# PSUM bank placement and cross-engine ordering of the layer-2 per-tile pipeline (transposed features, logits, tail)

A Trainium2 kernel in raw Bass, reviewed for correctness before it was run.

## The reference

~~~python
import numpy as np
import jax
import jax.numpy as jnp
def _softmax(x, axis=-1):
    return jax.nn.softmax(x, axis=axis)
def _gelu(x):
    return jax.nn.gelu(x, approximate=True)
def _silu(x):
    return jax.nn.silu(x)
def _sigmoid(x):
    return jax.nn.sigmoid(x)
def _layernorm(x, axis=-1, eps=1e-05):
    m = jnp.mean(x, axis=axis, keepdims=True)
    v = jnp.var(x, axis=axis, keepdims=True)
    return (x - m) / jnp.sqrt(v + eps)
def _scatter_add(tgt, idx, src, axis=0):
    return tgt.at[idx].add(src)
def _segment_sum(src, seg, n):
    return jax.ops.segment_sum(src, seg, n)
kernel_name = 'mk_gps_d1_gnn_r8_c18a45'
def setup_inputs(seed: int=0):
    np.random.seed(seed)
    _w = jnp.asarray
    def _rec_inputs():
        import jax
        import jax.numpy as jnp
        _gk = jax.random.key(seed)
        x = -0.0003713 + 1 * jax.random.normal(jax.random.fold_in(_gk, 1), (6250, 256), jnp.float32)
        src = jax.random.randint(jax.random.fold_in(_gk, 2), (100000,), 0, 6250, jnp.int32)
        dst = jnp.minimum((6250 * jax.random.uniform(jax.random.fold_in(_gk, 3), (100000,)) ** 2.0).astype(jnp.int32), 49999)
        _o = jnp.argsort(dst, stable=True)
        src = src[_o]
        dst = dst[_o]
        return (x, src, dst)
    x, src, dst = _rec_inputs()
    def _L0_gnn_setup():
        import jax, jax.numpy as jnp
        import numpy as np
        N_NODES = 6250
        N_EDGES = 100000
        IN_FEATS = 256
        HIDDEN = 256
        def _sage_conv(x, src, dst, Wl, bl, Wr):
            msg = x[src]
            agg = jax.ops.segment_sum(msg, dst, num_segments=N_NODES)
            cnt = jax.ops.segment_sum(jnp.ones((src.shape[0],), dtype=x.dtype), dst, num_segments=N_NODES)
            mean = agg / jnp.maximum(cnt, 1.0)[:, None]
            return mean @ Wl.T + bl + x @ Wr.T
        key = jax.random.key(seed)
        ks = jax.random.split(key, 8)
        x = jax.random.normal(ks[0], (N_NODES, IN_FEATS), dtype=jnp.float32)
        edge_index = jax.random.randint(ks[1], (2, N_EDGES), 0, N_NODES, dtype=jnp.int32)
        s = 1.0 / np.sqrt(IN_FEATS)
        W1l = jax.random.uniform(ks[2], (HIDDEN, IN_FEATS), minval=-s, maxval=s, dtype=jnp.float32)
        b1 = jax.random.uniform(ks[3], (HIDDEN,), minval=-s, maxval=s, dtype=jnp.float32)
        W1r = jax.random.uniform(ks[4], (HIDDEN, IN_FEATS), minval=-s, maxval=s, dtype=jnp.float32)
        s2 = 1.0 / np.sqrt(HIDDEN)
        W2l = jax.random.uniform(ks[5], (HIDDEN, HIDDEN), minval=-s2, maxval=s2, dtype=jnp.float32)
        b2 = jax.random.uniform(ks[6], (HIDDEN,), minval=-s2, maxval=s2, dtype=jnp.float32)
        W2r = jax.random.uniform(ks[7], (HIDDEN, HIDDEN), minval=-s2, maxval=s2, dtype=jnp.float32)
        return {'x': x, 'edge_index': edge_index, 'W1l': W1l, 'b1': b1, 'W1r': W1r, 'W2l': W2l, 'b2': b2, 'W2r': W2r}
    _L0_gnn_all = _L0_gnn_setup()
    _L0_gnn_in = {k: v for k, v in _L0_gnn_all.items() if k in ('W1l', 'b1', 'W1r', 'W2l', 'b2', 'W2r')}
    del _L0_gnn_all
    def _L0_mix_setup():
        import jax, jax.numpy as jnp
        import numpy as np
        N, F, C, H = (32, 512, 256, 8)
        D = C // H
        EPS_ATTN = 1e-06
        EPS_LN = 1e-05
        def layer_norm(x, g, b):
            mu = jnp.mean(x, axis=-1, keepdims=True)
            var = jnp.var(x, axis=-1, keepdims=True)
            return (x - mu) * jax.lax.rsqrt(var + EPS_LN) * g + b
        key = jax.random.key(seed)
        ks = jax.random.split(key, 8)
        s = 1.0 / np.sqrt(C)
        return {'x': jax.random.normal(ks[0], (N, F, C), jnp.float32), 'Wqkv': jax.random.uniform(ks[1], (3 * C, C), jnp.float32, -s, s), 'ln1_g': jnp.ones((C,), jnp.float32), 'ln1_b': jnp.zeros((C,), jnp.float32), 'W1': jax.random.uniform(ks[2], (C, C), jnp.float32, -s, s), 'b1': jax.random.uniform(ks[3], (C,), jnp.float32, -s, s), 'W2': jax.random.uniform(ks[4], (C, C), jnp.float32, -s, s), 'b2': jax.random.uniform(ks[5], (C,), jnp.float32, -s, s), 'ln2_g': jnp.ones((C,), jnp.float32), 'ln2_b': jnp.zeros((C,), jnp.float32)}
    _L0_mix_all = _L0_mix_setup()
    _L0_mix_in = {k: v for k, v in _L0_mix_all.items() if k in ('Wqkv', 'ln1_g', 'ln1_b', 'W1', 'b1', 'W2', 'b2', 'ln2_g', 'ln2_b')}
    del _L0_mix_all
    def _L0_ffn_setup():
        import jax, jax.numpy as jnp
        import numpy as np
        C = 256
        HID = 1024
        E = 8
        TEMP = 1.0
        key = jax.random.key(seed)
        ks = jax.random.split(key, 7)
        x = jax.random.normal(ks[0], (8, 2048, C), dtype=jnp.float32)
        W1 = jax.random.normal(ks[1], (C, HID), dtype=jnp.float32) * 0.02
        b1 = jnp.zeros((HID,), dtype=jnp.float32)
        Wg = jax.random.normal(ks[2], (HID, E), dtype=jnp.float32) * 0.02
        bg = jnp.zeros((E,), dtype=jnp.float32)
        Wd = jax.random.normal(ks[3], (E, HID, C), dtype=jnp.float32) * 0.02
        bd = jnp.zeros((E, C), dtype=jnp.float32)
        return {'x': x, 'W1': W1, 'b1': b1, 'Wg': Wg, 'bg': bg, 'Wd': Wd, 'bd': bd}
    _L0_ffn_all = _L0_ffn_setup()
    _L0_ffn_in = {k: v for k, v in _L0_ffn_all.items() if k in ('W1', 'b1', 'Wg', 'bg', 'Wd', 'bd')}
    del _L0_ffn_all
    return {'x': x, 'src': src, 'dst': dst, 'L0_gnn_W1l': _L0_gnn_in['W1l'], 'L0_gnn_b1': _L0_gnn_in['b1'], 'L0_gnn_W1r': _L0_gnn_in['W1r'], 'L0_gnn_W2l': _L0_gnn_in['W2l'], 'L0_gnn_b2': _L0_gnn_in['b2'], 'L0_gnn_W2r': _L0_gnn_in['W2r'], 'L0_mix_Wqkv': _L0_mix_in['Wqkv'], 'L0_mix_ln1_g': _L0_mix_in['ln1_g'], 'L0_mix_ln1_b': _L0_mix_in['ln1_b'], 'L0_mix_W1': _L0_mix_in['W1'], 'L0_mix_b1': _L0_mix_in['b1'], 'L0_mix_W2': _L0_mix_in['W2'], 'L0_mix_b2': _L0_mix_in['b2'], 'L0_mix_ln2_g': _L0_mix_in['ln2_g'], 'L0_mix_ln2_b': _L0_mix_in['ln2_b'], 'L0_ffn_W1': _L0_ffn_in['W1'], 'L0_ffn_b1': _L0_ffn_in['b1'], 'L0_ffn_Wg': _L0_ffn_in['Wg'], 'L0_ffn_bg': _L0_ffn_in['bg'], 'L0_ffn_Wd': _L0_ffn_in['Wd'], 'L0_ffn_bd': _L0_ffn_in['bd']}
def reference(x, src, dst, L0_gnn_W1l, L0_gnn_b1, L0_gnn_W1r, L0_gnn_W2l, L0_gnn_b2, L0_gnn_W2r, L0_mix_Wqkv, L0_mix_ln1_g, L0_mix_ln1_b, L0_mix_W1, L0_mix_b1, L0_mix_W2, L0_mix_b2, L0_mix_ln2_g, L0_mix_ln2_b, L0_ffn_W1, L0_ffn_b1, L0_ffn_Wg, L0_ffn_bg, L0_ffn_Wd, L0_ffn_bd):
    import jax
    import jax.numpy as jnp
    def _L0_gnn_ref(x, edge_index, W1l, b1, W1r, W2l, b2, W2r):
        import jax, jax.numpy as jnp
        import numpy as np
        N_NODES = 6250
        N_EDGES = 100000
        IN_FEATS = 256
        HIDDEN = 256
        def _sage_conv(x, src, dst, Wl, bl, Wr):
            msg = x[src]
            agg = jax.ops.segment_sum(msg, dst, num_segments=N_NODES)
            cnt = jax.ops.segment_sum(jnp.ones((src.shape[0],), dtype=x.dtype), dst, num_segments=N_NODES)
            mean = agg / jnp.maximum(cnt, 1.0)[:, None]
            return mean @ Wl.T + bl + x @ Wr.T
        src, dst = (edge_index[0], edge_index[1])
        h = jax.nn.relu(_sage_conv(x, src, dst, W1l, b1, W1r))
        out = _sage_conv(h, src, dst, W2l, b2, W2r)
        return out
    def _L0_mix_ref(x, Wqkv, ln1_g, ln1_b, W1, b1, W2, b2, ln2_g, ln2_b):
        import jax, jax.numpy as jnp
        import numpy as np
        N, F, C, H = (32, 512, 256, 8)
        D = C // H
        EPS_ATTN = 1e-06
        EPS_LN = 1e-05
        def layer_norm(x, g, b):
            mu = jnp.mean(x, axis=-1, keepdims=True)
            var = jnp.var(x, axis=-1, keepdims=True)
            return (x - mu) * jax.lax.rsqrt(var + EPS_LN) * g + b
        n, f, c = x.shape
        qkv = jnp.einsum('nfc,oc->nfo', x, Wqkv)
        q, k, v = jnp.split(qkv, 3, axis=-1)
        q = q.reshape(n, f, H, D)
        k = k.reshape(n, f, H, D)
        v = v.reshape(n, f, H, D)
        q = jax.nn.elu(q) + 1.0
        k = jax.nn.elu(k) + 1.0
        kv = jnp.einsum('nshd,nshm->nhmd', k, v)
        ksum = jnp.sum(k, axis=1)
        z = 1.0 / (jnp.einsum('nlhd,nhd->nlh', q, ksum) + EPS_ATTN)
        t = jnp.einsum('nlhd,nhmd,nlh->nlhm', q, kv, z)
        t = t.reshape(n, f, c)
        x1 = layer_norm(t + x, ln1_g, ln1_b)
        h = jax.nn.gelu(jnp.einsum('nfc,oc->nfo', x1, W1) + b1, approximate=False)
        y = jnp.einsum('nfc,oc->nfo', h, W2) + b2
        return layer_norm(y + x1, ln2_g, ln2_b)
    def _L0_ffn_ref(x, W1, b1, Wg, bg, Wd, bd):
        import jax, jax.numpy as jnp
        import numpy as np
        C = 256
        HID = 1024
        E = 8
        TEMP = 1.0
        orig_shape = x.shape
        xf = x.reshape(-1, orig_shape[-1])
        H = jax.nn.gelu(xf @ W1 + b1, approximate=False)
        probs = jax.nn.softmax((H @ Wg + bg) / TEMP, axis=-1)
        assign = jnp.argmax(probs, axis=-1)
        out = jnp.zeros_like(xf)
        for e in range(Wd.shape[0]):
            y = H @ Wd[e] + bd[e]
            sel = (assign == e)[:, None]
            out = out + jnp.where(sel, probs[:, e:e + 1] * y, 0.0)
        return out.reshape(orig_shape)
    edge_index = jnp.stack([src, dst])
    xn = _layernorm(x, axis=-1)
    x = x + _L0_gnn_ref(xn, edge_index, L0_gnn_W1l, L0_gnn_b1, L0_gnn_W1r, L0_gnn_W2l, L0_gnn_b2, L0_gnn_W2r) + _L0_mix_ref(xn[None], L0_mix_Wqkv, L0_mix_ln1_g, L0_mix_ln1_b, L0_mix_W1, L0_mix_b1, L0_mix_W2, L0_mix_b2, L0_mix_ln2_g, L0_mix_ln2_b)[0]
    x = x + _L0_ffn_ref(_layernorm(x, axis=-1)[None], L0_ffn_W1, L0_ffn_b1, L0_ffn_Wg, L0_ffn_bg, L0_ffn_Wd, L0_ffn_bd)[0]
    return x
_drawn_inputs = setup_inputs
def setup_inputs(seed=0):
    import zlib
    import numpy as np
    out = dict(_drawn_inputs(seed))
    spreads = {'L0_mix_ln1_g': (1.0, 0.2),
     'L0_mix_ln1_b': (0.0, 0.1),
     'L0_mix_ln2_g': (1.0, 0.2),
     'L0_mix_ln2_b': (0.0, 0.1),
     'L0_ffn_b1': (0.0, 0.8),
     'L0_ffn_bg': (0.0, 0.784),
     'L0_ffn_bd': (0.0, 0.8)}
    factors = {'L0_gnn_b1': 6.922,
     'L0_gnn_b2': 3.1,
     'L0_mix_Wqkv': 8.0,
     'L0_mix_b1': 8.0,
     'L0_mix_b2': 3.258,
     'L0_ffn_W1': 5.435,
     'L0_ffn_Wg': 5.781,
     'L0_ffn_Wd': 6.593}
    for name, (base, spread) in spreads.items():
        noise = np.random.default_rng([zlib.crc32(name.encode()), seed]).standard_normal(out[name].shape)
        drawn = base * np.exp(spread * noise) if base else spread * noise
        out[name] = jnp.asarray(drawn.astype(out[name].dtype))
    for name, factor in factors.items():
        out[name] = (out[name] * factor).astype(out[name].dtype)
    return out
~~~

## The kernel before

This version failed with a data race:

~~~text
PsumBankConflict: PSUM bank conflict (core 0): PE WRITE(bank2) and the earlier Activation READ(bank2) both use PSUM bank 2, partitions 0-31, and nothing orders them: the earlier instruction is Activation instruction #1034 and engine PE is only synchronized with Activation instructions through #1032. Two engines may not access one 2048-byte PSUM bank within the same 32-partition quadrant at the same time, reads included and whether or not their bytes overlap (here partitions 0-127 on Activation and 0-127 on PE): the bank is one single-ported RAM per partition and the hardware does not arbitrate. On trn2 the NEFF runs to completion and NRT reports TRAINIUM_NC_ERROR_TYPE_PSUM_COLLISION (NRT_EXEC_COMPLETED_WITH_ERR, code 1004), a colliding read can return corrupted data and a colliding Activation or DVE write is mostly dropped; measured for every pairing of a PE write, an Activation read or write and a DVE read or write in one block, clean across quadrants and across banks. Order the two with a semaphore wait, or put them on different banks. (neuron-cc's scheduler fences such pairs, in a pass concourse does not run; Tile serializes the accesses to each PSUM bank.)
Prior Instruction I-6667 : ACT Activation wait:S[pe_tr2]>=R[Activation_tmp_6664] out=[dt.float32@mT_set:[[256, 128], [1, 256]]] in=[dt.float32@bank2_set:[[512, 128], [1, 256]], 0, 1, 0] func=ActivationFunctionType.Copy  update:S[a_meanT2]++1
[cut]
~~~

Parts that the change does not touch are left out, as marked.

~~~python
from contextlib import ExitStack
import concourse.bass as bass
import concourse.mybir as mybir
F32, F16, BF16, I32 = mybir.dt.float32, mybir.dt.float16, mybir.dt.bfloat16, mybir.dt.int32
ALU, ACT, AX = mybir.AluOpType, mybir.ActivationFunctionType, mybir.AxisListType
P = 128
N, C, EDGES = 6250, 256, 100000
CH = C // P
TILES = -(-N // P)
LAST_ROWS = N - (TILES - 1) * P
SC = 4
SUPER = EDGES // (SC * P) + 2
PAD_NODE = TILES * P - 1
ITEMS = SUPER + TILES - 1
RING = 4
HEADS, HD = 8, 32
HID, NE = 1024, 8
HJ = HID // P
SLOTS = (N + NE * (P - 1)) // P
EPS_LN, EPS_ATTN = 1e-5, 1e-6
ITEMS_A, ITEMS_B, ITEMS_2 = 2, 3, 5
NS = ITEMS_2
NO_ROW = 1 << 20
SPLIT_AT = 3
RB_SLOTS = 8
OB_SLOTS = 4
HROW = HID + C
assert SLOTS % RB_SLOTS == 0 and RB_SLOTS % OB_SLOTS == 0
OPENED = 16
assert ITEMS == TILES * (ITEMS_A + ITEMS_B) == TILES * ITEMS_2
GROUP = 7
assert TILES % GROUP == 0
HALVES = [(0, 4), (4, GROUP)]
STORED = [(0, 2), (2, 4), (4, GROUP)]
# ... lines 35 to 59 left out
def build(nc, x, srcL, dstL, dst_tail, w, out):
    with ExitStack() as ctx:
        def sb(name, shape, dt=F32):
            return ctx.enter_context(nc.sbuf_tensor(name, shape, dt))
        def sem(name):
            return ctx.enter_context(nc.semaphore(name))
        def dram(name, shape, dt=F32):
            return nc.dram_tensor(name, shape, dt, kind="Internal").ap()
# ... lines 68 to 75 left out
        G = sb("G", [P, RING, SC, 2 * C], F16)
        S = sb("S", [P, NS, SC, P], F16)
# ... lines 78 to 89 left out
        RC = sb("RC", [P, TILES])
# ... lines 91 to 97 left out
        HL = sb("HL", [P, 2 * C], F16)
# ... lines 99 to 102 left out
        BIAS = 3 * C + HID + NE
# ... lines 104 to 142 left out
        HT = abuf[:, 0:4, :].rearrange("p a b -> p (a b)").rearrange("p (j t) -> p j t", j=HJ)
        Hb = mbuf[:, 0:HID]
        HT2 = mbuf[:, HID:2 * HID].rearrange("p (j t) -> p j t", j=HJ)
        x1T = sb("x1T", [P, CH, P])
        m_s, m_t = (sb(n, [P, C]) for n in ("m_s", "m_t"))
        Gf = G.rearrange("p a b c -> p (a b c)").bitcast(F32)
        xhl = G.rearrange("p a b c -> p (a b) c")[:, 0:GROUP, :]
# ... lines 150 to 152 left out
        LG = sb("LG", [P, TILES, NE])
# ... lines 154 to 172 left out
        OL = Gf[:, 0:GROUP * P].rearrange("p (t r) -> p t r", r=P)
        RH = Gf[:, GROUP * P:GROUP * (P + 3 * SLOTS)].rearrange("p (t k s) -> p t k s", k=3, s=SLOTS)
        node_g, node_s = sb("node_g", [P, SLOTS], I32), sb("node_s", [P, SLOTS], I32)
        prob_s, place = sb("prob_s", [P, SLOTS]), sb("place", [P, SLOTS])
        RB = res.rearrange("p a c -> p (a c)")[:, 0:RB_SLOTS * HROW].rearrange("p (t c) -> p t c", c=HROW)
        o_sb = Gf[:, 0:OB_SLOTS * C].rearrange("p (t c) -> p t c", c=C)
        pb = [ctx.enter_context(nc.psum_tensor(f"bank{i}", [P, 512], F32)) for i in range(8)]
        AGG, CNT, FT, FO, B4, B5, B6, B7 = pb
        FH = FT[:, C:2 * C]
        FR = B7
# ... lines 183 to 198 left out
        VN = Line(sem("v_norm"), ["xn"])
        VL = Line(sem("v_low"), ["lo"])
        AN = Line(sem("a_norm"), ["hi"])
        AXN = Line(sem("a_xnT"), ["xnT"], credit=1)
        PN = Line(sem("pe_norm"), ["tr"], credit=1)
        VI = Line(sem("v_item"), ["S"])
        PI = Line(sem("pe_item"), ["sum"], credit=NS)
# ... lines 206 to 210 left out
        VR1 = Line(sem("v_res1"), ["res"], credit=4)
        AX1 = Line(sem("a_xT1"), ["xT"])
        AR1 = Line(sem("a_relu1"), ["relu"], credit=2)
        PT1 = Line(sem("pe_tr1"), ["tr1"])
# ... lines 215 to 218 left out
        VX2 = Line(sem("v_x2"), ["x2"] + ln_names("G") + ["xf"])
        VL2 = Line(sem("v_lg2"), ["lg"], credit=4)
        PT2 = Line(sem("pe_tr2"), ["tr1"])
        PO2 = Line(sem("pe_o2"), ["o"])
        PX2 = Line(sem("pe_x2"), ["tr"], credit=2)
        PG2 = Line(sem("pe_hid2"), ["h0", "h1"])
        PQ2 = Line(sem("pe_hidT2"), ["t0", "t1"], credit=1)
        PL2 = Line(sem("pe_lg2"), ["lg"], credit=3)
        AT2 = Line(sem("a_x2T"), ["xT"])
        AG2 = Line(sem("a_hid2"), ["g0", "g1"], credit=1)
        AH2 = Line(sem("a_hidT2"), ["e0", "e1"], credit=1)
        AXA = Line(sem("a_xTA"), ["xT"])
        AMA = Line(sem("a_mixa"), ["ek", "rk", "v", "eq", "rq"], credit=1)
        VMA = Line(sem("v_mixa"), ["one", "k", "q"], credit=1)
        PMA = Line(sem("pe_mixa"), ["kv", "q"], credit=1)
        PAC = Line(sem("pe_acc"), ["acc"], credit=1)
        v_kv = Line(sem("v_kv"), [f"s{i}" for i in range(20)])
        PMt = Line(sem("pe_att"), ["t"])
        PMB = Line(sem("pe_mlp"), ["tr", "w1", "w2"], credit=1)
        AS2 = Line(sem("a_s2"), ["s2"], credit=2)
        AMB = Line(sem("a_mlp"), ["x1T0", "x1T1", "gl0", "gl1"])
        VD = Line(sem("v_ln"), ["st2", "ag2", "den", "rc", "tz", "s", "st1", "ag1"] + chain_names("")
# ... lines 241 to 243 left out
        VP = Line(sem("v_perm"), [x + h for h in "01" for x in ("row", "tile", "node", "prob")])
        PP = Line(sem("pe_perm"), ["sum0", "sum1"])
# ... lines 246 to 248 left out
        VT = Line(sem("v_tailT"), ["e1"], credit=2)
        VO = Line(sem("v_out"), ["o"], credit=2)
        AT = Line(sem("a_tailT"), ["e0"], credit=2)
        PT = Line(sem("pe_tailT"), ["t0", "t1"])
        PY = Line(sem("pe_y"), ["y"], credit=2)
# ... lines 254 to 303 left out
        def _(e):
# ... lines 305 to 371 left out
            EVERY = SUPER // RING // NE
# ... lines 373 to 386 left out
        def _(e):
# ... lines 388 to 393 left out
            for layer in range(2):
                table = (xh_d, hh_d)[layer]
                if layer == 0:
                    for u in range(len(STORED)):
                        e.wait_ge(d_xst[u], OPENED + 32 * (TILES // GROUP))
                    PN.wait(e, "tr", TILES - 1)
                    e.wait_ge(d_edges, 32)
                    e.wait_ge(s_tab, 1)
# ... lines 402 to 442 left out
        def _(e):
# ... lines 444 to 448 left out
            e.sem_inc(PI.sem, PI.credit)
            for l in (AXN, PN, VB1, AH1, VR1, AR1, VL2, PX2, PL2, PQ2, AG2, AH2, AMA, VMA, PMA, PAC, PMB, AS2, VD, VO, VT, AT, PY):
                e.sem_inc(l.sem, l.credit)
            e.wait_ge(p_const, 5)
# ... lines 453 to 595 left out
            for h in range(CH):
                acc = B6[:, h * (P + 1):(h + 1) * (P + 1)]
                for q in range(P // HD):
                    a = slice(q * HD, (q + 1) * HD)
# ... lines 600 to 614 left out
            def to_stats(i, first, second, items):
# ... lines 616 to 631 left out
                step("tz", at(lambda: e.tensor_tensor(
                    m_t.rearrange("p (h q m) -> p h q m", h=CH, m=HD), blocks[:, :, 0:P].rearrange("p h (q m) -> p h q m", m=HD),
                    zd.rearrange("p (h q) -> p h q", h=CH).unsqueeze(3).to_broadcast([P, CH, P // HD, HD]), ALU.mult)))
                after("tz")
                if first:
                    e.wait_ge(d_lx, i * 16 + 16)
                step("s", at(lambda: e.tensor_tensor(m_s[:], m_t[:], xnS, ALU.add)))
                after("s")
                step("st1", at(lambda: e.bn_stats(lnt[:, 16:22], m_s[:])))
# ... lines 641 to 650 left out
            def from_stats(i, first, second, meanwhile=lambda: None):
# ... lines 652 to 654 left out
                if first and not isinstance(i, int) or i == 1:
                    PMB.wait(e, "tr", i, 1)
                step("n1", at(lambda: e.tensor_scalar(m_x1, m_s[:], lnt[:, 0:1], lnt[:, 6:7], ALU.subtract, ALU.mult)))
                if not (first and second):
                    after("n1")
                step("n2", mo(lambda: e.scalar_tensor_tensor(m_t[:], m_o, lnt[:, 2:3], lng2, ALU.subtract, ALU.mult)))
                got = meanwhile()
                after("n2")
                step("res", mo(lambda: e.scalar_tensor_tensor(res_tile(i - 2), m_t[:], lnt[:, 7:8], res_tile(i - 2),
                                                              ALU.mult, ALU.add)))
                return got
# ... lines 666 to 682 left out
            def finish2(t, g):
# ... lines 684 to 686 left out
                def x2(t):
# ... lines 688 to 691 left out
                    layer_norm(e, VX2, t, "G", res_tile(t))
                    PX2.wait(e, "tr", t, 1)
                    VX2.done(e.tensor_scalar(m_t[:], res_tile(t), lnt[:, 0:1], lnt[:, 6:7], ALU.subtract, ALU.mult), "xf")
                def logits(t):
                    PL2.wait(e, "lg", t)
                    VL2.done(e.tensor_copy(LG[:, bass.ds(t, 1), :].rearrange("p a e -> p (a e)"), B6[:, 0:NE]), "lg")
                part(e, t, 0, mean_of)
                part(e, t, 1, x2)
# ... lines 700 to 715 left out
            for t in range(TILES, TILES + 3):
                finish2(t, None)
            VL2.wait(e, "lg", TILES - 1)
            VX2.wait(e, "x2", TILES - 1)
            n_rt = [0]
# ... lines 721 to 789 left out
            PP.wait(e, "sum1", TILES // GROUP - 1)
            nodes, probs, there = (FT[:, k * SLOTS:(k + 1) * SLOTS] for k in range(3))
            rt(e.tensor_copy(node_g[:], nodes))
            rt(e.tensor_scalar(place[:], there, -float(NO_ROW), float(NO_ROW), ALU.mult, ALU.add))
# ... lines 794 to 801 left out
            def result(i, u, turn):
                PY.wait(e, "y", i)
                if turn is not None:
                    e.wait_ge(d_out[u % OB_SLOTS], turn)
                    hold(e, "DVE")
                VO.done(e.scalar_tensor_tensor(o_sb[:, u % OB_SLOTS, :], (B6, FT)[u % 2][:, 0:C],
                                               prob_s[:, bass.ds(i, 1)], RB[:, u, HID:HROW], ALU.mult, ALU.add), "o")
            per = 16 * (RB_SLOTS // OB_SLOTS)
            for first, jj in turns(e, SLOTS // RB_SLOTS):
                for u in range(RB_SLOTS):
                    i = jj * RB_SLOTS + u
                    evacuate(i, u)
                    if u > 0:
                        v = u - 1
                        if v >= OB_SLOTS:
                            result(i - 1, v, jj * per + 16 * (v // OB_SLOTS))
                        else:
                            result(i - 1, v, None if first else jj * per)
                    elif not first:
                        result(i - 1, RB_SLOTS - 1, jj * per - 16)
            result(SLOTS - 1, RB_SLOTS - 1, 16 * (SLOTS // OB_SLOTS) - 16)
        @block.scalar
        def _(e):
            e.wait_ge(s_const, 1)
            e.wait_ge(s_var, 1)
            e.activation(sd[:], mv[:, :, 1], ACT.Sqrt, bias=epsb[:, 0:1]).then_inc(a_setup, 1)
            def transposed(i, u):
                PN.wait(e, "tr", i)
                AXN.done(e.activation(xnT[:, :, bass.ds(i * P, P)],
                                      pb[4 + u % 2][:, 0:C].rearrange("p (h t) -> p h t", h=CH), ACT.Copy), "xnT")
            with e.Fori(0, TILES // GROUP) as g:
                for u in range(GROUP):
                    i = g * GROUP + u
                    VN.wait(e, "xn", i)
                    AN.done(e.activation(xhl[:, u, 0:C], xb[:, u, :], ACT.Copy), "hi")
                    if u > 0:
                        transposed(i - 1, u - 1)
                transposed(g * GROUP + GROUP - 1, GROUP - 1)
            e.wait_ge(s_tab, 1)
            e.wait_ge(d_w, 16 * 20)
            def xT_copy(line, dst_ap, i):
                line.done(e.activation(dst_ap, xnT[:, :, bass.ds(i * P, P)], ACT.Copy), "xT")
            def finish1(t):
                def relu(t):
                    PH1.wait(e, "h", t)
                    VB1.wait(e, "hlo", t, 1)
                    AR1.done(e.activation(hb[:], FO[:, 0:C], ACT.Relu), "relu")
                def store(t):
                    VB1.wait(e, "hlo", t)
                    e.dma_start(hh_d[bass.ds(t * P, P), :], HL[:]).then_inc(d_h, 16)
                def meanT(t):
                    PT1.wait(e, "tr1", t)
                    AM1.done(e.activation(mT[:], FT[:, 0:C].rearrange("p (h t) -> p h t", h=CH), ACT.Copy), "mT")
                def hiddenT(t):
                    PB1.wait(e, "tr2", t)
                    AH1.done(e.activation(hT[:], FH.rearrange("p (h t) -> p h t", h=CH), ACT.Copy), "hT")
                part(e, t, 1, meanT)
                part(e, t, 2, hiddenT)
                part(e, t, 1, relu)
                part(e, t, 0, lambda t: xT_copy(AX1, xTs[:], t))
                part(e, t, 2, store)
            def finishes(items):
                for k, t, c, last in items:
                    with e.If(last == 1):
                        finish1(t)
            AXN.wait(e, "xnT", TILES - 1)
            e.wait_ge(s_gb2, 1)
            xT_copy(AXA, xTm, 0)
            with e.Fori(0, TILES) as i:
                PMA.wait(e, "kv", i)
                VMA.wait(e, "k", i, 1)
                AMA.done(e.activation(ek, B4[:, 0:C], ACT.Exp), "ek")
                AMA.done(e.activation(rk, B4[:, 0:C], ACT.Relu), "rk")
                PAC.wait(e, "acc", i, 1)
                AMA.done(e.activation(v1[:, :, 0:P], B4[:, C:2 * C].rearrange("p (h t) -> p h t", h=CH), ACT.Copy), "v")
                PMA.wait(e, "q", i)
                hold(e, "Activation")
                with e.If(i < TILES - 1):
                    AXA.done(e.activation(xTm, xnT[:, :, bass.ds(within(e, i + 1, TILES - 1) * P, P)], ACT.Copy), "xT")
                VMA.wait(e, "q", i, 1)
                AMA.done(e.activation(eq, B5[:, 0:C], ACT.Exp), "eq")
                AMA.done(e.activation(rq, B5[:, 0:C], ACT.Relu), "rq")
                finishes(body_items(e, i, 0, ITEMS_A, 0))
                VMA.wait(e, "q", i)
                e.dma_start(qT_d[bass.ds(i * P, P), :], qb).then_inc(d_q, 16)
            e.wait_ge(d_q, OPENED + 16 * TILES)
            for u in range(len(STORED)):
                e.wait_ge(d_xst[u], OPENED + 32 * (TILES // GROUP))
            def load_b(i):
                e.dma_start(xnS, xn_d[bass.ds(i * P, P), :]).then_inc(d_lx, 16)
                e.dma_start(qS, qT_d[bass.ds(i * P, P), :].rearrange("p (h t) -> p h t", h=CH)).then_inc(d_lq, 16)
            load_b(0)
            def next_loads(i):
                VD.wait(e, "s", i)
                PMt.wait(e, "t", i)
                load_b(i + 1)
            def turn_b(i, stage):
                if stage >= 2:
                    PMB.wait(e, "w2", i - 2)
                    VD.wait(e, "n2", i, 1)
                    AS2.done(e.activation(m_o, B6[:, 0:C], ACT.Copy), "s2")
                if stage >= 1 and stage <= 3:
                    PMB.wait(e, "tr", i - 1)
                    for h in range(CH):
                        AMB.done(e.activation(x1T[:, h, :], B5[:, h * P:(h + 1) * P], ACT.Identity, scale=lnT[:, h:h + 1],
                                              bias=lnT[:, CH + h:CH + h + 1]), f"x1T{h}")
                items = body_items(e, i, 1, ITEMS_B, TILES * ITEMS_A) if stage <= 2 else []
                finishes(items[0:1])
                if stage >= 1 and stage <= 3:
                    PMB.wait(e, "w1", i - 1)
                    for h in range(CH):
                        AMB.done(e.activation(hTm[:, h, :], B5[:, h * P:(h + 1) * P], ACT.Gelu, bias=mb1[:, h:h + 1]), f"gl{h}")
                finishes(items[1:])
                if stage < 2:
                    next_loads(i)
                elif stage == 2:
                    with e.If(i < TILES - 1):
                        next_loads(i)
            turn_b(0, 0)
            turn_b(1, 1)
            with e.Fori(2, TILES) as i:
                turn_b(i, 2)
            for t in range(TILES, TILES + 3):
                finish1(t)
            turn_b(TILES, 3)
            turn_b(TILES + 1, 4)
            PMB.wait(e, "w2", TILES - 1)
            VD.wait(e, "res", TILES + 1)
            PB1.wait(e, "r2", TILES - 1)
            e.dma_start(fbd_f, w["fbd"].rearrange("e c -> (e c)").partition_broadcast(3)).then_inc(d_fbd, 16)
            def finish2(t):
                def meanT(t):
                    PT2.wait(e, "tr1", t)
                    AM2.done(e.activation(mT[:], FT[:, 0:C].rearrange("p (h t) -> p h t", h=CH), ACT.Copy), "mT")
                def xT(t):
                    PX2.wait(e, "tr", t)
                    AT2.done(e.activation(x1T[:], FH.rearrange("p (h t) -> p h t", h=CH), ACT.Copy), "xT")
                def hiddenT(t):
                    PL2.wait(e, "lg", t, 1)
                    for b in range(2):
                        PQ2.wait(e, f"t{b}", t)
                        AH2.done(e.activation(HT[:, b * 4:b * 4 + 4, :].rearrange("p j t -> p (j t)"),
                                              (CNT, B7)[b][:], ACT.Copy), f"e{b}")
                def hid(t):
                    PQ2.wait(e, "t1", t, 1)
                    e.wait_ge(d_sth, t * 16 + OPENED)
                    for b in range(2):
                        PG2.wait(e, f"h{b}", t)
                        AG2.done(e.activation(Hb[:, b * 512:b * 512 + 512], pb[4 + b][:], ACT.Gelu), f"g{b}")
                    AG2.wait(e, "g1", t)
                    hold(e, "Activation")
                    e.dma_start(hx_d[bass.ds(t * P, P), 0:HID], Hb).then_inc(d_sth, 16)
                def store(t):
                    VX2.wait(e, "x2", t)
                    hold(e, "Activation")
                    e.dma_start(hx_d[bass.ds(t * P, P), HID:HROW], res[:, bass.ds(t, 1), :].rearrange("p a c -> p (a c)")
                                ).then_inc(d_store2, 16)
                part(e, t, 1, meanT)
                part(e, t, 2, xT)
                part(e, t, 3, hiddenT)
                part(e, t, 2, hid)
                part(e, t, 1, store)
            with e.Fori(0, TILES) as i:
                for k, t, c, last in body_items(e, i, 2, ITEMS_2, 0):
                    with e.If(last == 1):
                        finish2(t)
            for t in range(TILES, TILES + 2):
                finish2(t)
            e.wait_ge(s_lmax, 1)
            e.activation(LG[:], LG[:], ACT.Exp).then_inc(a_rt, 1)
            for first, jj in turns(e, SLOTS // 2):
                for u in range(2):
                    i = jj * 2 + u
                    PT.wait(e, "t0", i)
                    PY.wait(e, "y", i, 2)
                    AT.done(e.activation((HT, HT2)[u][:, 0:HJ // 2, :].rearrange("p j t -> p (j t)"), (B4, FO)[u][:], ACT.Copy), "e0")
        @block.tensor
        def _(e):
            e.wait_ge(s_const, 1)
            with e.Fori(0, TILES // GROUP) as g:
                for u in range(GROUP):
                    i = g * GROUP + u
                    VN.wait(e, "xn", i)
                    e.wait_ge(AXN.sem, g * GROUP + (u - 1 if u else 0) + AXN.credit)
                    for h in range(CH):
                        ins = e.transpose(pb[4 + u % 2][:, h * P:(h + 1) * P], xb[:, u, h * P:(h + 1) * P], ident[:])
                    PN.done(ins, "tr")
            e.wait_ge(s_tab, 1)
            e.wait_ge(d_w, 16 * 20)
            AXN.wait(e, "xnT", TILES - 1)
            e.wait_ge(s_gb2, 1)
            def clear(a):
                e.matmul(a, zero16[0:1, 0:P], zero16[0:1, 0:a.shape[1]], start=True, stop=False,
                         skip_group_check=True)
            clear(AGG[:])
            clear(CNT[:, 0:1])
            clear(B6[:])
            def add_item(item, u, layer):
                k, t, c, last = item
                slot = within(e, c & (RING - 1), RING - 1)
                e.wait_ge(s_ready, c + (layer * SUPER + 1))
                VI.wait(e, "S", k + layer * ITEMS)
                for j in range(SC):
                    if layer == 0:
                        e.matmul(CNT[:, 0:1], S[:, u, j, :], ones16[:, 0:1], start=False, stop=False,
                                 skip_group_check=True)
                    ins = e.matmul(AGG[:], S[:, u, j, :], G[:, bass.ds(slot, 1), j, :].rearrange("p a c -> p (a c)"),
                                   start=False, stop=False, skip_group_check=True)
                PI.done(ins, "sum")
            def transposes(bank, off, a):
                for h in range(CH):
                    ins = e.transpose(bank[:, off + h * P:off + (h + 1) * P], a[:, h * P:(h + 1) * P], ident[:])
                return ins
            def finish1(t):
                def tr2(t):
                    AR1.wait(e, "relu", t)
                    AH1.wait(e, "hT", t, 1)
                    PB1.done(transposes(FT, C, hb), "tr2")
                def out1(t):
                    AX1.wait(e, "xT", t)
                    AR1.wait(e, "relu", t, 1)
                    for h in range(CH):
                        e.matmul(FO[:, 0:C], xTs[:, h, :], w1r[:, h, :], start=(h == 0), stop=False)
                    e.matmul(FO[:, 0:C], ones3[:], gb1, start=False, stop=False)
                    AM1.wait(e, "mT", t)
                    for h in range(CH):
                        ins = e.matmul(FO[:, 0:C], mT[:, h, :], w1l[:, h, :], start=False, stop=(h == CH - 1))
                    PH1.done(ins, "h")
                def r2(t):
                    AH1.wait(e, "hT", t)
                    VR1.wait(e, "res", t, 1)
                    PB1.done(matmuls(e, FR[:, 0:C], [(hT[:, 0, :], w2r[:, 0, :]), (hT[:, 1, :], w2r[:, 1, :]),
                                                     (ones3[:], gb2)]), "r2")
                def tr1(t):
                    VM1.wait(e, "mean", t)
                    clear(AGG[:])
                    clear(CNT[:, 0:1])
                    PT1.done(transposes(FT, 0, mean), "tr1")
                part(e, t, 1, out1)
                part(e, t, 2, tr2)
                part(e, t, 2, r2)
                part(e, t, 0, tr1)
            def items_of(items, us, layer, finish):
                for u in us:
                    add_item(items[u], u, layer)
                    with e.If(items[u][3] == 1):
                        finish(items[u][1])
            def accumulate(i):
                VMA.wait(e, "k", i)
                AMA.wait(e, "v", i)
                for h in range(CH):
                    ins = e.matmul(B6[:, h * (P + 1):(h + 1) * (P + 1)], kb[:, h * P:(h + 1) * P], v1[:, h, :],
                                   start=False, stop=False, skip_group_check=True)
                PAC.done(ins, "acc")
            for first, i in turns(e, TILES):
                if not first:
                    accumulate(i - 1)
                AMA.wait(e, "v", i, 1)
                AXA.wait(e, "xT", i)
                PMA.done(matmuls(e, B4[:], [(xTm[:, h, :], wkv[:, h, :]) for h in range(CH)]), "kv")
                AMA.wait(e, "rq", i, 1)
                for d in range(CH):
                    ins = matmuls(e, B5[:, d * P:(d + 1) * P], [(wq[:, h, d * P:(d + 1) * P], xTm[:, h, :]) for h in range(CH)])
                PMA.done(ins, "q")
                items_of(body_items(e, i, 0, ITEMS_A, 0), range(ITEMS_A), 0, finish1)
            accumulate(TILES - 1)
            e.wait_ge(v_kv.sem, 1 + 2 * CH * (P // HD))
            def turn_b(i, stage):
                mlp, items = stage in (1, 2, 3), None
                if stage <= 2:
                    e.wait_ge(d_lq, i * 16 + 16)
                    VD.wait(e, "tz", i, 1)
                    for h in range(CH):
                        ins = e.matmul(B4[:, h * (P + 4):(h + 1) * (P + 4)], qS[:, h, :], KVs[:, h, :], start=True, stop=True)
                    PMt.done(ins, "t")
                if mlp:
                    VD.wait(e, "n1", i - 1)
                    PMB.done(transposes(B5, 0, m_x1), "tr")
                if stage <= 2:
                    items = body_items(e, i, 1, ITEMS_B, TILES * ITEMS_A)
                if mlp:
                    AMB.wait(e, "x1T1", i - 1)
                    for d in range(CH):
                        ins = matmuls(e, B5[:, d * P:(d + 1) * P], [(mw1[:, h, d * P:(d + 1) * P], x1T[:, h, :]) for h in range(CH)])
                    PMB.done(ins, "w1")
                if stage <= 2:
                    items_of(items, range(ITEMS_B), 0, finish1)
                if mlp:
                    AMB.wait(e, "gl1", i - 1)
                    AS2.wait(e, "s2", i - 2) if stage > 1 else None
                    out2 = [(hTm[:, h, :], mw2[:, h, :], B6[:, 0:C]) for h in range(CH)] + [(ones3[:], mb2, B6[:, 0:C])]
                    out2 += [(x1T[:, h, :], ident[:], B6[:, h * P:(h + 1) * P]) for h in range(CH)]
                    for n, (a, b, o) in enumerate(out2):
                        ins = e.matmul(o, a, b, start=(n == 0), stop=(n == len(out2) - 1), skip_group_check=True)
                    PMB.done(ins, "w2")
            turn_b(0, 0)
            turn_b(1, 1)
            with e.Fori(2, TILES) as i:
                turn_b(i, 2)
            for t in range(TILES, TILES + 3):
                finish1(t)
            turn_b(TILES, 3)
            VR1.wait(e, "res", TILES - 1)
            def finish2(t):
                def out2(t):
                    AM2.wait(e, "mT", t)
                    PO2.done(matmuls(e, FO[:, 0:C], [(mT[:, h, :], w2l[:, h, :]) for h in range(CH)]), "o")
                def trx(t):
                    VX2.wait(e, "xf", t)
                    PX2.done(transposes(FT, C, m_t), "tr")
                def hidden(t):
                    AT2.wait(e, "xT", t)
                    for b in range(2):
                        n = slice(b * 512, b * 512 + 512)
                        AG2.wait(e, f"g{b}", t, 1)
                        PG2.done(matmuls(e, pb[4 + b][:], [(ones3[:], fb1[:, n])] + [(x1T[:, h, :], fw1[:, h, n]) for h in range(CH)]),
                                 f"h{b}")
                def hiddenT(t):
                    for b in range(2):
                        AG2.wait(e, f"g{b}", t)
                        AH2.wait(e, f"e{b}", t, 1)
                        for q in range(4):
                            ins = e.transpose((CNT, B7)[b][:, q * P:(q + 1) * P], Hb[:, (b * 4 + q) * P:(b * 4 + q + 1) * P], ident[:])
                        PQ2.done(ins, f"t{b}")
                def logits(t):
                    AH2.wait(e, "e1", t)
                    VL2.wait(e, "lg", t, 1)
                    PL2.done(matmuls(e, B6[:, 0:NE], [(HT[:, j, :], fwg[:, j, :]) for j in range(HJ)] + [(ones3[:], fbg)]), "lg")
                def tr1(t):
                    VM2.wait(e, "mean", t)
                    clear(AGG[:])
                    PT2.done(transposes(FT, 0, mean), "tr1")
                part(e, t, 2, trx)
                part(e, t, 3, hiddenT)
                part(e, t, 1, out2)
                part(e, t, 2, hidden)
                part(e, t, 3, logits)
                part(e, t, 0, tr1)
            with e.Fori(0, TILES) as i:
                items_of(body_items(e, i, 2, ITEMS_2, 0), range(ITEMS_2), 1, finish2)
            for t in range(TILES, TILES + 3):
                finish2(t)
            e.wait_ge(s_onehot, 1)
            e16 = E16.rearrange("p t e -> p (t e)")
            e.matmul(B4[:, 0:TILES * NE], upper[:], e16, start=True, stop=True)
            e.matmul(B5[:, 0:TILES * NE], ones16[:], e16, start=True, stop=True).then_inc(pe_rt, 1)
            clear(FT[:, 0:3 * SLOTS])
            with e.Fori(0, TILES // GROUP) as g:
                for h, (a, b) in enumerate(HALVES):
                    VP.wait(e, f"prob{h}", g)
                    for u in range(a, b):
                        ins = e.matmul(FT[:, 0:3 * SLOTS], OL[:, u, :], RH[:, u, :, :].rearrange("p k s -> p (k s)"),
                                       start=False, stop=False, skip_group_check=True)
                    PP.done(ins, f"sum{h}")
            e.wait_ge(d_wd, 16 * NE)
            e.wait_ge(s_fbd, 1)
            e.wait_ge(s_et, 1)
            def slotT(i, u, turn):
                e.wait_ge(d_rb[u], turn * 16 + 16)
                for b in range(2):
                    (AT, VT)[b].wait(e, ("e0", "e1")[b], i, 2)
                    for q in range(4):
                        ins = e.transpose(((B4, B5), (FO, B7))[u % 2][b][:, q * P:(q + 1) * P],
                                          RB[:, u, (b * 4 + q) * P:(b * 4 + q + 1) * P], ident[:])
                    PT.done(ins, f"t{b}")
            def y(i, u, ex):
                VO.wait(e, "o", i, 2)
                acc = (B6, FT)[u % 2][:, 0:C]
                for j in range(HJ):
                    if j == 0:
                        AT.wait(e, "e0", i)
                    elif j == HJ // 2:
                        VT.wait(e, "e1", i)
                    e.matmul(acc, (HT, HT2)[u % 2][:, j, :], wd[:, j, bass.ds(ex, 1), :].rearrange("p a c -> p (a c)"),
                             start=(j == 0), stop=False)
                PY.done(e.matmul(acc, ones3[:], fbd[:, bass.ds(ex, 1), :].rearrange("p a c -> p (a c)"),
                                 start=False, stop=True), "y")
            def expert(i):
                return e.value_load(et[0:1, bass.ds(i, 1)], min_val=0, max_val=NE - 1)
            for first, jj in turns(e, SLOTS // RB_SLOTS):
                for u in range(RB_SLOTS):
                    i = jj * RB_SLOTS + u
                    before = not (first and u == 0)
                    ex = expert(i - 1) if before else None
                    slotT(i, u, jj)
                    if before:
                        y(i - 1, (u - 1) % RB_SLOTS, ex)
            y(SLOTS - 1, RB_SLOTS - 1, expert(SLOTS - 1))
def kernel(**inputs):
    import numpy as np
    import concourse.bacc as bacc
    from concourse.bass_utils import run_bass_kernel_spmd
    a = {k: np.asarray(v) for k, v in inputs.items()}
    pad = SUPER * SC * P - EDGES
    src = np.concatenate([a["src"], np.zeros(pad, np.int32)])
    dst = np.concatenate([a["dst"], np.full(pad, PAD_NODE, np.int32)])
    laid = {
        "x": a["x"],
        "srcL": src.reshape(SUPER * SC, P).T, "dstL": dst.reshape(SUPER * SC, P).T,
        "dst_tail": dst[SC * P - 1::SC * P],
        "w1lT": a["L0_gnn_W1l"].T, "w1rT": a["L0_gnn_W1r"].T, "w2lT": a["L0_gnn_W2l"].T, "w2rT": a["L0_gnn_W2r"].T,
        "gb1": a["L0_gnn_b1"], "gb2": a["L0_gnn_b2"],
        "wqkvT": a["L0_mix_Wqkv"].T, "mw1T": a["L0_mix_W1"].T, "mw2T": a["L0_mix_W2"].T,
        "ln1_gL": a["L0_mix_ln1_g"].reshape(CH, P).T, "ln1_bL": a["L0_mix_ln1_b"].reshape(CH, P).T, "ln2_g": a["L0_mix_ln2_g"], "ln2_b": a["L0_mix_ln2_b"],
        "mb1L": a["L0_mix_b1"].reshape(CH, P).T, "mb2": a["L0_mix_b2"],
        "fw1": a["L0_ffn_W1"], "fb1": a["L0_ffn_b1"],
        "fwg": a["L0_ffn_Wg"], "fbg": a["L0_ffn_bg"], "fwd": a["L0_ffn_Wd"], "fbd": a["L0_ffn_bd"],
    }
    nc = bacc.Bacc("TRN2", target_bir_lowering=False, num_devices=1)
    arrays, ap = {}, {}
    for name, v in laid.items():
        v = np.ascontiguousarray(v)
        arrays[f"in_{name}_dram"] = v
        ap[name] = nc.dram_tensor(f"in_{name}_dram", v.shape, mybir.dt.from_np(v.dtype), kind="ExternalInput").ap()
    out = nc.dram_tensor("out_0_dram", (N, C), F32, kind="ExternalOutput").ap()
    build(nc, ap.pop("x"), ap.pop("srcL"), ap.pop("dstL"), ap.pop("dst_tail"), ap, out)
    r = run_bass_kernel_spmd(nc, [arrays], core_ids=[0])
    return r.results[0]["out_0_dram"]
~~~

## The change

The second graph layer finishes each node tile in a software pipeline across PE, ACT and DVE. The transposes of the normalised features move from the upper half of bank 2, shared with the mean transposes, to the upper half of bank 6, whose first columns hold the expert logits. PE now waits until DVE has copied out the logits of two tiles earlier; with the move, the transposes can run ahead of the second-layer matmul without touching a bank that ACT is still reading.

~~~diff
--- before.py
+++ after.py
@@ -934,9 +934,9 @@
                     PT2.wait(e, "tr1", t)
                     AM2.done(e.activation(mT[:], FT[:, 0:C].rearrange("p (h t) -> p h t", h=CH), ACT.Copy), "mT")
                 def xT(t):
                     PX2.wait(e, "tr", t)
-                    AT2.done(e.activation(x1T[:], FH.rearrange("p (h t) -> p h t", h=CH), ACT.Copy), "xT")
+                    AT2.done(e.activation(x1T[:], B6[:, C:2 * C].rearrange("p (h t) -> p h t", h=CH), ACT.Copy), "xT")
                 def hiddenT(t):
                     PL2.wait(e, "lg", t, 1)
                     for b in range(2):
                         PQ2.wait(e, f"t{b}", t)
@@ -1107,9 +1107,10 @@
                     AM2.wait(e, "mT", t)
                     PO2.done(matmuls(e, FO[:, 0:C], [(mT[:, h, :], w2l[:, h, :]) for h in range(CH)]), "o")
                 def trx(t):
                     VX2.wait(e, "xf", t)
-                    PX2.done(transposes(FT, C, m_t), "tr")
+                    VL2.wait(e, "lg", t, 2)
+                    PX2.done(transposes(B6, C, m_t), "tr")
                 def hidden(t):
                     AT2.wait(e, "xT", t)
                     for b in range(2):
                         n = slice(b * 512, b * 512 + 512)
~~~

## The check

The check is the build for the chip, then a run in the instruction-level simulator with its race detector on. The run must end, and the outputs must be finite and agree with the reference within bounds. The ways it can end:

A. it passes
B. a data race: two accesses to the same memory (SBUF, PSUM or DRAM) that nothing orders, a PSUM bank conflict among them
C. a semaphore race: a wait that different increments can meet, or an increment or clear that is not ordered with a wait and can change what the wait sees
D. deadlock or hang: instructions wait on each other for ever, whether the build finds the cycle, the simulator stops, or the run times out
E. NaN or inf turns up in an output or on the way
F. wrong values: finite, but they differ from the reference by more than the check allows
G. a read of memory that was never written or still holds another tile's data, or an access out of bounds
H. the build refuses the kernel: no space, an operand or instruction that the hardware rules do not allow, or a check of the builder such as low-precision accumulation
I. the chip stops the program with an error

## The review, before the run

The reported conflict was `trx(t-2)` writing bank 2 while ACT's `meanT(t-1)` read it. `out2`, which waits for `AM2`, comes later in the same `finish2`. After the edit only `tr1` and `meanT` use bank 2 in layer 2. `out2(t-1)` waits `AM2.wait(e, "mT", t)` before `tr1(t)`, so that bank is ordered.

**Bank 6, new sharing.** For tile τ, `trx(τ)` runs in finish τ+2.
- The last logits PE wrote before it are those of τ-2, in finish τ+1. `VL2.wait(e, "lg", t, 2)` covers exactly DVE's read of those.
- ACT's `xT(τ)` waits `PX2`, so it follows that DVE read through PE.
- `logits(τ-1)` comes later in finish τ+2, after `hidden(τ)` has passed `AT2.wait(e, "xT", t)`. PE's logits write and DVE's next read therefore both follow ACT's read.
- `trx(τ+1)` follows `hidden(τ)` in PE order, so it follows the ACT read too.

**Bank 6 on entry.** The last ACT read is `AS2` of tile TILES-1. DVE's statistics and `n2` use `m_o`, and `xf(0)` comes later in DVE order. `VX2.wait(e, "xf", t)` should therefore carry the ordering, although the DVE wait on `AS2` is in a part left out.

**Credits.** `VL2` has one name and credit 4, and its credit is issued in DVE's list. At t=0 with back 2 the threshold is 4-2+1 = 3, which is met. At t=2 it needs 5, one real logits copy. Credits and completions both come from DVE.

**Accumulation bits.** The transposes clear bank 6's bits but not its data, and no logits group is open at that point. Each logits group opens and closes back to back. The PSUM page of the Trainium skill says that `first_mm` clears the bits of a whole bank and not its data, so column halves may be shared this way.

**Other layer-2 buffers.**
- FO: `trx(t)` waits `xf` of t before `out2(t+1)` overwrites FO. Safe.
- Banks 1 and 7: `AH2.wait(e, f"e{b}", t, 1)`. Safe.
- Banks 4 and 5: `AG2` back 1. Safe.
- `Hb`: `PQ2` back 1, plus `d_sth`. Safe.
- `HT`: `PL2` back 1. Safe.
- `m_t`: `PX2` back 1. Safe.
- Shapes and dtypes: `B6[:, C:2 * C]` is 256 fp32 columns inside a 512-column bank, the same shape as `FH`. Numerics are unchanged.

**Tail counts, the place that deserves the least trust.** The earlier run stopped near the first `trx`, so the end of this pipeline has not been reached in this form. TILES is 49.
- PE runs `for t in range(TILES, TILES + 3): finish2(t)`, with `hiddenT` and `logits` at lag 3. At t=51 it reaches tile 48.
- DVE's tail also goes to TILES + 2.
- ACT has `part(e, t, 3, hiddenT)` but its tail is `for t in range(TILES, TILES + 2): finish2(t)`, so t is 49 and 50.
- Lag 3 on ACT then reaches only tiles 46 and 47. `hiddenT(48)` is never issued on ACT. Lags 1 and 2 (`meanT`, `xT`, `hid`, `store`) do reach tile 48.

`AH2` has two names and credit 1, so ACT leaves it at 1 + 2·48 = 97. On PE, `hiddenT(48)` needs at most 97 and proceeds. `logits(48)` then waits `AH2.wait(e, "e1", t)`, which is 1 + 2·48 + 2 = 99. Nothing else increments it.

ACT has moved on to `e.wait_ge(s_lmax, 1)`. DVE is waiting for the logits of tile 48 on the way to `VL2.wait(e, "lg", TILES - 1)`. All three engines are then stuck.

This relies on `part(e, t, lag, f)` calling `f(t - lag)` when that lies within 0..TILES-1. Its body is left out. The producer and consumer lags fit that reading, and finish1's tail of three calls with maximum lag 2 on ACT shows that out-of-range calls are skipped.

Chances: A 0.17, B 0.10, C 0.02, D 0.65, E 0.01, F 0.02, G 0.01, H 0.01, I 0.01.

Forecast: D

## The result

The version deadlocked.

~~~text
DeadlockException: Deadlock detected!
simulate(): machine quiescent with 7 timeline(s) still parked — deadlock:
  core 0 I-10096: parked on SemWait { wait: SyncWait { sync_type: semaphore, id: 177, ant_name: Some("a_hidT2"), wait_mode: sem_ge_imm, wait_value: Some(100), wait_reg: None }, receive_overhead_ns: 12 }
  core 0 I-337: parked on SemWait { wait: SyncWait { sync_type: semaphore, id: 205, ant_name: Some("d_out0"), wait_mode: sem_ge_imm, wait_value: Some(224), wait_reg: None }, receive_overhead_ns: 0 }
  core 0 I-5037: parked on SemWait { wait: SyncWait { sync_type: semaphore, id: 174, ant_name: Some("pe_lg2"), wait_mode: sem_ge_imm, wait_value: Some(52), wait_reg: None }, receive_overhead_ns: 7 }
  core 0 I-5039: parked on DeviceAcquire { device: Engine { engine: DVE, component: WAIT_STAGE }, role: OTHER, parts: DeviceParts { mask: 65535, mode: 0 } }
  core 0 I-7305: parked on SemWait { wait: SyncWait { sync_type: semaphore, id: 137, ant_name: Some("s_lmax"), wait_mode: sem_ge_imm, wait_value: Some(1), wait_reg: None }, receive_overhead_ns: 8 }
  core 0 I-7307: parked on DeviceAcquire { device: Engine { engine: Activation, component: WAIT_STAGE }, role: OTHER, parts: DeviceParts { mask: 65535, mode: 0 } }
  core 0 I-776: parked on SemWait { wait: SyncWait { sync_type: semaphore, id: 195, ant_name: Some("s_perm"), wait_mode: sem_ge_imm, wait_value: Some(1), wait_reg: None }, receive_overhead_ns: 8 }
  The program has branches, so an instruction said to be still to come may never run.
  Core 0: PE is stuck at I-10096 (EventSemaphore, just before kernel.py:300): a_hidT2 (Sem177) is 98 and must be >= 100. Everything found on this core that adds to it has run; DVE I-1181 (EventSemaphore) is the last in program order.
  Core 0: DVE is stuck at I-5037 (TensorCopy, kernel.py:697): pe_lg2 (Sem174) is 51 and must be >= 52. PE I-10105 (Matmult, kernel.py:300) would add 1, but comes 9 instructions after I-10096, where PE is stuck.
  Core 0: PL is stuck at I-776 (RegisterMove, just before kernel.py:429): s_perm (Sem195) is 0 and must be >= 1. DVE I-5219 (EventSemaphore, just before kernel.py:797) would add 1, but comes 92 instructions after I-5037, where DVE is stuck.
  Core 0: ACT is stuck at I-7305 (Activation, kernel.py:971): s_lmax (Sem137) is 0 and must be >= 1. DVE I-5046 (EventSemaphore, just before kernel.py:733) would add 1, but comes 5 instructions after I-5037, where DVE is stuck.
[cut]
~~~

## The repair

A later version passed the same check. Against the failing version:

~~~diff
--- before.py
+++ after.py
@@ -959,19 +959,19 @@
                 part(e, t, 1, meanT)
                 part(e, t, 2, xT)
                 part(e, t, 3, hiddenT)
                 part(e, t, 2, hid)
                 part(e, t, 1, store)
             with e.Fori(0, TILES) as i:
                 for k, t, c, last in body_items(e, i, 2, ITEMS_2, 0):
                     with e.If(last == 1):
                         finish2(t)
-            for t in range(TILES, TILES + 2):
+            for t in range(TILES, TILES + 3):
                 finish2(t)
             e.wait_ge(s_lmax, 1)
             e.activation(LG[:], LG[:], ACT.Exp).then_inc(a_rt, 1)
             for first, jj in turns(e, SLOTS // 2):
                 for u in range(2):
                     i = jj * 2 + u
                     PT.wait(e, "t0", i)
                     PY.wait(e, "y", i, 2)
                     AT.done(e.activation((HT, HT2)[u][:, 0:HJ // 2, :].rearrange("p j t -> p (j t)"), (B4, FO)[u][:], ACT.Copy), "e0")
~~~

## Why

**The fault.** The stall comes from a tail loop on ACT that is one trip too short. It is not in the edited lines. In layer 2, ACT runs `part(e, t, 3, hiddenT)`, but after its main loop it has only `for t in range(TILES, TILES + 2): finish2(t)`. With TILES = 49 the tail calls are t = 49 and t = 50. A part of lag 3 then reaches tiles 46 and 47. Tile 48 would need t = 51, which ACT never issues. PE's tail, `for t in range(TILES, TILES + 3): finish2(t)`, does reach t = 51, and so does DVE's.

**The arithmetic.** `AH2 = Line(sem("a_hidT2"), ["e0", "e1"], credit=1)` counts two completions per tile.
- ACT completed `hiddenT` for tiles 0 to 47, which is 48 tiles and 96 increments.
- The tool reads 98, so the initial credit is worth 2. That fits one credit counted for each of the two names. The body of `Line` is left out.
- The wait `AH2.wait(e, "e1", t)` for tile 48 needs 2 + 2·48 + 2 = 100. This is the `wait_value: Some(100)` on which PE is parked.
- DVE's wait on `pe_lg2` fits the same tile. `PL2` has one name and credit 3. It holds 3 + 48 = 51 after the logits of tiles 0 to 47, and the logits of tile 48 need 52.

**The order on each engine.**
- PE, in `finish2(51)`, runs `hiddenT` before `logits`. On `AH2`, the transposes of tile 48 wait only for the copies of tile 47, so 98 is enough. PE then stops in `logits`, before its matmuls. The tool places the increment of `pe_lg2` 9 instructions further on, which matches the HJ = 8 weight matmuls and one bias matmul.
- DVE is at the copy of those logits (I-5037). The increment of `s_lmax` comes after it.
- ACT has left its tail loop and is at the `Exp`, behind `e.wait_ge(s_lmax, 1)`. No `AH2.done` follows in its code.
- The Pool waits for `s_perm`, which DVE would raise later still.

The root is a missing increment rather than a closed ring. The tool says that everything found that adds to `a_hidT2` has run. ACT's own wait only follows from PE being stuck.

**Why it appeared now.** The short tail stands unchanged in the version before, whose run reported a bank 2 conflict instead. Whether that version would have stalled here without the conflict was not run.

**The repair.** The only line changed is ACT's tail range, now `TILES + 3`. At t = 51 ACT runs `hiddenT(48)`. Its wait `PL2.wait(e, "lg", t, 1)` needs 51, which is present. Its `PQ2` waits are met by the transposes that PE issues before the stuck wait. The copies write `HT` and bring `a_hidT2` to 100, so PE, DVE and ACT go on. This is a cure: the wait stays, and the work it waits for is now issued.

The move of the transposes to bank 6 and the added `VL2.wait(e, "lg", t, 2)` are untouched by the repair, and the later version passed with them. They did not cause the stall.

**Not settled.** The body of `part` is left out. That it skips tiles outside 0 to 48 is inferred from the tails and agrees with the counts. How `Line` scales its credit is inferred from 98 and 100.

## On a chip

It would hang on a chip as well: the code issues no further increment of `a_hidT2`, so PE's wait for 100 can never be met. The Trainium skill's page on debugging hangs lists an unsatisfiable set of semaphore waits among the causes of a hang, and an execute that outlives the timeout ends as `NRT_TIMEOUT` or status 1204. A chip run was not made.

## The review in hindsight

The forecast was right, for the right reason. The deciding step was to set the lag of each part against the number of tail calls on each engine: "Lag 3 on ACT then reaches only tiles 46 and 47." The review then named the stuck wait, `logits(48)` on `AH2`, and placed ACT at `s_lmax` and DVE at the missing logits, as the tool did.

The counts on `AH2` were each one too low. "`AH2` has two names and credit 1, so ACT leaves it at 1 + 2·48 = 97" took the printed credit as the whole initial value. The run shows 98 against 100, so the credit counts once per name. The shortfall of 2 is the same either way. The definition of `Line` is left out, so the scaling could not be read, and the figures should have been marked as resting on an assumption.

The review also cleared the bank 6 sharing, and the later version passed with it in place.

## What to carry to other kernels

In a software pipeline spread over several engines, compare for each engine the largest lag among its parts with the number of tail calls after the loop. Where the loop makes one call per tile and nothing else drains the pipeline, the last tile is finished only if the tail has at least as many calls as the largest lag, and every producer must reach the same last tile as its consumer. When a fix removes an error that stopped an earlier run, check the code beyond that point too: here the next fault lay in lines that the change did not touch. Take the final semaphore value and the last wait together, since, where each increment adds 1, the gap between them counts the increments that this wait still lacks.
